# A change to a kernel

A Trainium2 kernel in raw Bass. Each change is traced through the code before it is run; then its result is given, and at the end why.

## The inputs

From the reference program:

~~~python
kernel_name = 'mk_metaformer_d1_conv_nhwc128_9d13c5'
~~~

The reference program's inputs, by name, type and shape:

~~~text
x: float32 [4, 256, 128, 128]
L0_conv_wq: float32 [256, 256]
L0_conv_wk: float32 [256, 256]
L0_conv_wv: float32 [256, 256]
L0_conv_wo: float32 [256, 256]
L0_conv_rq: float32 [16, 16, 128, 128]
L0_conv_rk: float32 [16, 16, 128, 128]
L0_conv_rv: float32 [16, 16, 128, 128]
L0_conv_Gq: float32 [16, 1, 1, 1]
L0_conv_Gk: float32 [16, 1, 1, 1]
L0_conv_Gv1: float32 [16, 1, 1, 1]
L0_conv_Gv2: float32 [16, 1, 1, 1]
L0_ffn_gate_w: float32 [64, 128]
L0_ffn_gate_b: float32 [64]
L0_ffn_weight1: float32 [64, 129, 512]
L0_ffn_weight2: float32 [64, 513, 128]
~~~

## The kernel

This version passes the check below. Parts that the changes do not touch are left out, as marked.

~~~python
from contextlib import ExitStack
import concourse.bass as bass
from concourse import mybir
P = 128
ALU = mybir.AluOpType
ACT = mybir.ActivationFunctionType
BF16 = mybir.dt.bfloat16
F32 = mybir.dt.float32
U32 = mybir.dt.uint32
AX_X = mybir.AxisListType.X
N, C, H, W = 4, 256, 128, 128
NH = 16
HD = C // NH
PIX = H * W
CHALF = C // P
EXPERTS, TOPK, HID = 64, 8, 512
CONV_EPS, TOKEN_EPS = 1e-6, 1e-5
ROOT = float(C) ** -0.25
BANK = 512
LARGEST = 3.4e38
class Scope:
    def __init__(self, nc, ctx, phase):
        self.nc, self.ctx, self.phase = nc, ctx, phase
    def sb(self, name, shape, dt=F32):
        return self.ctx.enter_context(self.nc.sbuf_tensor(f"{self.phase}_{name}", shape, dt))
    def ps(self, name, shape, dt=F32):
        return self.ctx.enter_context(self.nc.psum_tensor(f"{self.phase}_{name}", shape, dt))
    def sem(self, name):
        return self.ctx.enter_context(self.nc.semaphore(f"{self.phase}_{name}"))
# ... lines 30 to 34 left out
def prepare(nc, d):
    with ExitStack() as ctx:
# ... lines 37 to 47 left out
        ident_zero, ident_ready = s.sem("ident_zero"), s.sem("ident_ready")
        w_loaded, gains_loaded = s.sem("w_loaded"), s.sem("gains_loaded")
        w_scaled, w_turned, w_copied, stored_w = s.sem("w_scaled"), s.sem("w_turned"), s.sem("w_copied"), s.sem("stored_w")
        rv_loaded = [s.sem(f"rv_loaded{u}") for u in range(2)]
        rv_turned, rv_copied = s.sem("rv_turned"), s.sem("rv_copied")
        rv_stored = [s.sem(f"rv_stored{u}") for u in range(2)]
        block = ctx.enter_context(nc.Block())
        @block.sync
        def _(sp):
            for m, name in enumerate(("wq", "wk", "wv", "wo")):
                sp.dma_start(w_in[:, m], d[name].rearrange("(a o) c -> o a c", a=CHALF)).then_inc(w_loaded, 16)
            for a in range(CHALF):
                for g in range(P // HD):
                    sp.dma_start(gain_v[g * HD:(g + 1) * HD, a:a + 1],
                                 d["Gv1"][a * (NH // CHALF) + g].rearrange("a b c -> a (b c)").to_broadcast([HD, 1])).then_inc(gains_loaded, 16)
            sp.dma_start(gain_rv[:, :], d["Gv2"].rearrange("h b c e -> (b c e) h").to_broadcast([P, HD])).then_inc(gains_loaded, 16)
            for t, name in enumerate(("Gq", "Gk")):
                sp.dma_start(gain_r[:, t:t + 1], d[name].rearrange("h b c e -> h (b c e)")).then_inc(gains_loaded, 16)
            with sp.Fori(0, NH // 2) as i:
                for u in range(2):
                    sp.wait_ge(rv_turned, 4 * (2 * i + u) + 4)
                    for j in (0, W // 2):
                        sp.dma_start(rv_in[u][j:j + W // 2, :, :], d["rv"][:, bass.ds(2 * i + u, 1), j:j + W // 2].rearrange("c h j w -> (h j) c w")).then_inc(rv_loaded[u], 16)
# ... lines 71 to 78 left out
        def _(act):
            with act.Fori(0, NH // 2) as i:
                for u in range(2):
                    act.wait_ge(rv_copied, 4 * (2 * i + u) + 8)
                    act.dma_start(d["rv_t"][bass.ds(2 * i + u, 1)].rearrange("h w x -> (h w) x"),
                                  rv_out[u][:, :, :].rearrange("w j c -> w (j c)")).then_inc(rv_stored[u], 16)
            for u in range(2):
                act.wait_ge(rv_stored[u], 16 * (NH // 2 + 1))
        @block.vector
        def _(dve):
# ... lines 89 to 91 left out
            dve.wait_ge(gains_loaded, 16 * (CHALF * (P // HD) + 3))
# ... lines 93 to 102 left out
            with dve.Fori(0, NH // 2) as i:
# ... lines 104 to 116 left out
        def _(pe):
# ... lines 118 to 127 left out
            with pe.Fori(0, NH // 2) as i:
                for u in range(2):
                    pe.wait_ge(rv_loaded[u], 32 * i + 32)
# ... lines 131 to 135 left out
ROWS = 8
# ... lines 137 to 139 left out
class LayerNorm:
    TICKS = 8
    def __init__(self, s, eps):
# ... lines 143 to 146 left out
        self.tick, self.squared, self.rooted = s.sem("ln_tick"), s.sem("ln_squared"), s.sem("ln_rooted")
# ... lines 148 to 152 left out
    def centre(self, dve, x, k):
        tick, base = self.tick, self.TICKS * k
        dve.wait_ge(tick, base + 2)
        return dve.tensor_tensor(self.xc[:, :, :], x, self.mean[:, :].unsqueeze(2).broadcast_to([P, GROUPS, W]), ALU.add)
# ... lines 157 to 168 left out
    def scale(self, dve, out, k):
# ... lines 170 to 179 left out
        return dve.tensor_tensor(out, self.xc[:, :, :], self.inv[:, :].unsqueeze(2).broadcast_to([P, GROUPS, W]), ALU.mult)
# ... lines 181 to 188 left out
def project(nc, d):
    with ExitStack() as ctx:
# ... lines 191 to 194 left out
        w_qk = s.sb("w_qk", [P, CHALF, NH, 2, HD])
        w_v = s.sb("w_v", [P, CHALF, C])
        qk_out = [s.sb(f"qk_out{u}", [P, 4, CHUNK]) for u in range(2)]
        v_out = [s.sb(f"v_out{u}", [P, NH, ROWS, HD]) for u in range(2)]
        qk_ps = s.ps("qk_ps", [P, 4, BANK])
        v_ps = s.ps("v_ps", [P, 4, BANK])
        ln = LayerNorm(s, CONV_EPS)
        w_loaded = s.sem("w_loaded")
        x_loaded = [s.sem(f"x_loaded{u}") for u in range(2)]
        centred, xn_ready = s.sem("centred"), s.sem("xn_ready")
        qk_done, qk_read = s.sem("qk_done"), s.sem("qk_read")
        v_done, v_read = s.sem("v_done"), s.sem("v_read")
        stored = [s.sem(f"stored{u}") for u in range(2)]
        v_stored = [s.sem(f"v_stored{u}") for u in range(2)]
# ... lines 209 to 211 left out
        def _(sp):
            for m in range(2):
                for a in range(CHALF):
                    sp.dma_start(w_qk[:, a, :, m, :], d["w_t"][m, a * P:(a + 1) * P, :].rearrange("c (h e) -> c h e", h=NH)).then_inc(w_loaded, 16)
            sp.dma_start(w_v[:, :, :], d["w_t"][2].rearrange("(a c) o -> c a o", a=CHALF)).then_inc(w_loaded, 16)
            sp.sem_inc(centred, 2)
            with sp.Fori(0, N) as n:
                with sp.Fori(0, H // ROWS // 2) as i:
                    for u in range(2):
                        k = n * (H // ROWS) + i * 2 + u
                        sp.wait_ge(centred, k + 1)
                        for a in range(CHALF):
                            sp.dma_start(x[u][:, a * ROWS:(a + 1) * ROWS, :].rearrange("c i w -> c (i w)"),
                                         x_in[bass.ds(n, 1), :, a, bass.ds((i * 2 + u) * CHUNK, CHUNK)].rearrange("n c x -> (n c) x")).then_inc(x_loaded[u], 16)
        @block.vector
        def _(dve):
            dve.sem_inc(v_done, 8)
            def body(k, u, first, last):
                def normalise(m, v):
# ... lines 231 to 234 left out
                    dve.wait_ge(v_done, 4 * m + 4)
                    ln.scale(dve, xn[v][:, :, :].rearrange("c a (i w) -> c (a i) w", w=W), m).then_inc(xn_ready, 1)
                if first:
# ... lines 238 to 242 left out
        def _(act):
            act.sem_inc(v_read, 4)
            act.sem_inc(qk_read, 4)
            for u in range(2):
                act.sem_inc(stored[u], 16)
                act.sem_inc(v_stored[u], 16)
            def body(k, u, first, last):
                def value(b):
                    act.wait_ge(v_done, 4 * k + b + 9)
                    if b == 0:
                        act.wait_ge(v_stored[u], 8 * k - 8 * u + 16)
                    act.activation(v_out[u][:, :, 2 * b:2 * b + 2, :].rearrange("w h i c -> w i h c"),
                                   v_ps[:, b].rearrange("w (i h c) -> w i h c", i=2, h=NH), ACT.Copy).then_inc(v_read, 1)
                def store(m, v):
                    act.wait_ge(qk_read, TILES * m + TILES + 4)
                    act.dma_start(d["qk"][:, bass.ds(m * CHUNK, CHUNK)].rearrange("(t o) x -> o t x", t=4), qk_out[v][:, :, :]).then_inc(stored[v], 16)
                    act.wait_ge(v_read, 4 * m + 8)
                    act.dma_start(d["v_t"][:, :, bass.ds(m * ROWS, ROWS), :].rearrange("h w i c -> w h (i c)"),
                                  v_out[v][:, :, :, :].rearrange("w h i c -> w h (i c)")).then_inc(v_stored[v], 16)
                if first:
# ... lines 263 to 265 left out
                for j in range(TILES):
                    act.wait_ge(qk_done, TILES * k + j + 1)
                    at = (j // 4) * BANK
                    act.activation(qk_out[u][:, j % 4, at:at + BANK], qk_ps[:, j % 4], ACT.Copy).then_inc(qk_read, 1)
                    if j == 1 and not first:
                        store(k - 1, 1 - u)
# ... lines 272 to 279 left out
                value(3)
                if last:
                    store(k, u)
            pipelined(act, NCHUNK, body)
            for u in range(2):
                act.wait_ge(stored[u], 16 * (NCHUNK // 2 + 1))
                act.wait_ge(v_stored[u], 16 * (NCHUNK // 2 + 1))
        @block.tensor
        def _(pe):
            pe.wait_ge(w_loaded, 80)
            with pe.Fori(0, NCHUNK // 2) as i:
                for u in range(2):
                    k = 2 * i + u
                    pe.wait_ge(xn_ready, k + 1)
                    for sub in range(2):
                        for j in range(4):
                            pe.wait_ge(qk_read, TILES * k + 4 * sub + j + 1)
                            for a in range(CHALF):
                                last = pe.matmul(qk_ps[:, j], w_qk[:, a, 4 * j:4 * j + 4].rearrange("c h t e -> c (h t e)"), xn[u][:, a, sub * BANK:(sub + 1) * BANK],
                                                 start=a == 0, stop=a == CHALF - 1)
                            last.then_inc(qk_done, 1)
                        for b in (2 * sub, 2 * sub + 1):
                            pe.wait_ge(v_read, 4 * k + b + 1)
                            for r in range(2):
                                row = 2 * b + r
                                for a in range(CHALF):
                                    last = pe.matmul(v_ps[:, b, r * C:(r + 1) * C], xn[u][:, a, row * W:(row + 1) * W], w_v[:, a, :],
                                                     start=a == 0, stop=a == CHALF - 1)
                            last.then_inc(v_done, 1)
IU = 64
HU = H // IU
UPH = N * HU
UNITS = NH * UPH
BUFS = 4
G = 4
# ... lines 315 to 325 stand in the diff
        s = Scope(nc, ctx, "att")
        rs = s.sb("rs", [P, JG, W])
        gain = s.sb("gain", [P, 1])
# ... lines 329 to 362 stand in the diff
            att_v_out = d["att_v"].rearrange("n c (i w) -> n c i w", w=W)
            def load_relative(h, a):
                for g in range(G):
                    for t in range(2):
                        at = slice(32 * g + HD * t, 32 * g + HD * t + HD)
                        j = g * JG + a * (JG // 2)
                        sp.dma_start(rs[at, a * (JG // 2):(a + 1) * (JG // 2), :].rearrange("c j w -> c (j w)"),
                                     tables[t][:, bass.ds(h, 1), j:j + JG // 2, :].rearrange("c h j w -> (c h) (j w)")).then_inc(rs_loaded[a], 16)
            def load_gain(h):
                for g in range(G):
                    for t in range(2):
                        at = slice(32 * g + HD * t, 32 * g + HD * t + HD)
                        sp.dma_start(gain[at, :], d["gain_t"][t, bass.ds(h, 1)].to_broadcast([HD, 1])).then_inc(gain_loaded, 16)
            def load_qk(h, k):
                pixel = (k // HU) * PIX + (k % HU) * IU * W
                for g in range(G):
                    sp.dma_start(qk[k % 2][32 * g:32 * g + 32, :, :],
                                 d["qk"][bass.ds(h * 32, 32), pixel:pixel + IU * W].rearrange("r (i w) -> r i w", w=W)[:, :, g * JG:(g + 1) * JG]).then_inc(qk_loaded[k % 2], 16)
            def load_own(h, k, half):
                pixel = (k // HU) * PIX + (k % HU) * IU * W + half * HROWS * W
                for t in range(2):
                    for g in range(G):
# ... lines 385 to 406 stand in the diff
                return (h, k + ahead) if k + ahead < UPH else (h + 1, k + ahead - UPH)
            def unit(h, k, u, started, left):
# ... lines 409 to 437 stand in the diff
            for k in range(2):
                load_qk(0, k)
            for half in range(2):
                load_own(0, 0, half)
            for k in range(UPH):
# ... lines 443 to 548 stand in the diff
            def read_relative(u, v, t):
                act.wait_ge(rel_done, ROUNDS * u + t + 1)
                if t == 0:
                    later(act, r_done, FILLS * (u - BUFS + 1))
# ... lines 553 to 559 stand in the diff
                for r in range(PR):
# ... lines 561 to 626 stand in the diff
                    dve.wait_ge(rel_read, ROUNDS * u + ROUNDS)
# ... lines 628 to 667 stand in the diff
            def scale_relative(h, a):
                half = slice(a * (JG // 2), (a + 1) * (JG // 2))
                pool.wait_ge(rs_loaded[a], 128 * h + 128)
# ... lines 671 to 685 stand in the diff
            with pool.Fori(0, NH - 1) as h:
                head(h, False)
            head(NH - 1, True)
def combine(nc, d):
    with ExitStack() as ctx:
        s = Scope(nc, ctx, "comb")
        PER = H // ROWS
        sum_v = [s.sb(f"sum_v{u}", [P, CHALF, CHUNK]) for u in range(2)]
        sum_r = [s.sb(f"sum_r{u}", [P, CHALF, STORES_R, ROWS, JT]) for u in range(2)]
        x = [s.sb(f"x{u}", [P, CHALF, CHUNK]) for u in range(2)]
        att = [s.sb(f"att{u}", [P, CHALF, CHUNK]) for u in range(2)]
        x1 = [s.sb(f"x1{u}", [P, CHALF, CHUNK]) for u in range(2)]
        tn = [s.sb(f"tn{u}", [P, GROUPS, W]) for u in range(2)]
        tnt = s.sb("tnt", [P, 4, BANK])
        logits = s.sb("logits", [P, P, H])
        wo = s.sb("wo", [P, CHALF, C])
        gate = s.sb("gate", [EXPERTS, W])
        gate_t = s.sb("gate_t", [P, EXPERTS])
        gate_b = s.sb("gate_b", [P, 1])
        ident = s.sb("ident", [P, P])
        top = s.sb("top", [P, TOPK])
        top_at = s.sb("top_at", [P, TOPK], U32)
        neg = s.sb("neg", [P, 1])
        expsum = s.sb("expsum", [P, 1])
        y_ps = s.ps("y_ps", [P, 4, BANK])
        t_ps = s.ps("t_ps", [P, 2, BANK])
        l_ps = s.ps("l_ps", [P, 2, BANK])
        ln = LayerNorm(s, TOKEN_EPS)
        consts_loaded, ident_zero, ident_ready, gate_turned, gate_ready = (s.sem(n) for n in ("consts_loaded", "ident_zero", "ident_ready", "gate_turned", "gate_ready"))
        loaded = [s.sem(f"loaded{u}") for u in range(2)]
        att_ready, y_done, x1_ready, centred, tn_ready = (s.sem(n) for n in ("att_ready", "y_done", "x1_ready", "centred", "tn_ready"))
        turned, tnt_ready, l_done, l_ready = (s.sem(n) for n in ("turned", "tnt_ready", "l_done", "l_ready"))
        x1_stored = [s.sem(f"x1_stored{u}") for u in range(2)]
        cleared, topped, found, negated, summed, cand_stored = (s.sem(n) for n in ("cleared", "topped", "found", "negated", "summed", "cand_stored"))
        block = ctx.enter_context(nc.Block())
        x_in, x1_out = (d[n].rearrange("n (a c) i w -> n c a (i w)", a=CHALF) for n in ("x", "out"))
        DMAS = 2 + 2 + 2
        def images(eng, body, after=None):
# ... lines 724 to 734 left out
        def _(sp):
# ... lines 736 to 739 left out
            with sp.Fori(0, N) as n:
                with sp.Fori(0, PER // 2) as i:
                    for u in range(2):
                        at = 2 * i + u
                        k = n * PER + at
                        sp.wait_ge(att_ready, 2 * k + 2)
                        for a in range(CHALF):
                            sp.dma_start(sum_v[u][:, a, :], d["att_v"].rearrange("n (a c) x -> n a c x", a=CHALF)[bass.ds(n, 1), a, :, bass.ds(at * CHUNK, CHUNK)]
                                         .rearrange("n c x -> (n c) x")).then_inc(loaded[u], 16)
                            sp.dma_start(sum_r[u][:, a].rearrange("c g i j -> c g (i j)"),
                                         d["att_r"].rearrange("n (a c) g i j -> n a c g (i j)", a=CHALF)[bass.ds(n, 1), a, :, :, bass.ds(at * ROWS * JT, ROWS * JT)]
                                         .rearrange("n c g x -> (n c) g x")).then_inc(loaded[u], 16)
                        sp.wait_ge(x1_ready, 4 * k + 4)
                        for a in range(CHALF):
                            sp.dma_start(x[u][:, a, :], x_in[bass.ds(n, 1), :, a, bass.ds(at * CHUNK, CHUNK)]
# ... lines 755 to 769 left out
        def _(pe):
# ... lines 771 to 784 left out
            def body(k, u, place):
# ... lines 786 to 791 left out
                for q in range(4):
                    pe.wait_ge(tnt_ready, 4 * k + q + 1)
                    a, rows = q // 2, range(4 * (q % 2), 4 * (q % 2) + 4)
                    for r, i in enumerate(rows):
# ... lines 796 to 798 left out
                for sub in range(2):
                    pe.wait_ge(l_ready, 2 * k + sub + 1)
                    for a in range(CHALF):
                        last = pe.matmul(l_ps[a * EXPERTS:(a + 1) * EXPERTS, sub], gate_t[:, :], tnt[:, 2 * a + sub, :], start=True, stop=True,
                                         tile_position=(0, a * EXPERTS))
# ... lines 804 to 806 left out
        def _(dve):
# ... lines 808 to 810 left out
            def residual(k, u, half_k):
                for b in range(4):
# ... lines 813 to 817 left out
                    at = slice(sub * BANK, (sub + 1) * BANK)
                    dve.tensor_tensor(x1[u][:, o, at], y_ps[:, b], x[u][:, o, at], ALU.add).then_inc(x1_ready, 1)
            def body(k, u, place):
# ... lines 821 to 823 left out
                rows = x1[u][:, :, :].rearrange("c a (i w) -> c (a i) w", w=W)
                ln.mean_of(dve, rows, k)
                ln.centre(dve, rows, k).then_inc(centred, 1)
# ... lines 827 to 831 left out
            def best(n):
                dve.wait_ge(l_ready, 2 * PER * n + 2 * PER + 2)
                dve.wait_ge(cand_stored, 48 * n + 48)
                dve.memset(neg[:, :], 0.0).then_inc(cleared, 1)
                every = logits[:, :, :].rearrange("p c i -> p (c i)")
                dve.max(top[:, :], every).then_inc(topped, 1)
                dve.wait_ge(cleared, n + 1)
# ... lines 839 to 843 left out
        def _(act):
# ... lines 845 to 851 left out
            def keep(k):
                for sub in range(2):
                    act.wait_ge(l_done, 2 * k + sub + 3)
                    row = (k % PER) * ROWS + 4 * sub
                    act.activation(logits[:, :, bass.ds(row, 4)].rearrange("p c i -> p i c"), l_ps[:, sub].rearrange("p (i c) -> p i c", i=4),
                                   ACT.Identity, bias=gate_b[:, :]).then_inc(l_ready, 1)
            def body(k, u, place):
# ... lines 859 to 862 left out
                for a in range(CHALF):
                    act.dma_start(x1_out[bass.ds(k // PER, 1), :, a, bass.ds((k % PER) * CHUNK, CHUNK)].rearrange("n c x -> (n c) x"),
                                  x1[u][:, a, :]).then_inc(x1_stored[u], 16)
                for q in range(4):
# ... lines 867 to 869 left out
                    act.activation(tnt[:, q], t_ps[:, q % 2], ACT.Copy).then_inc(tnt_ready, 1)
                if place == PER - 1:
                    keep(k)
            def exponentials(n):
# ... lines 874 to 876 left out
                act.activation(every, every, ACT.Exp, bias=neg[:, :], accum_out=expsum[:, :]).then_inc(summed, 1)
                act.wait_ge(summed, n + 1)
                for name, tile in (("cand", top), ("cand_at", top_at), ("cand_sum", expsum)):
                    act.dma_start(d[name][bass.ds(n, 1)].rearrange("n p k -> (n p) k"), tile[:, :]).then_inc(cand_stored, 16)
# ... lines 881 to 885 left out
SLOTS = N * TOPK // 2
COLS = TOPK // 2
TOKENS = N * C * H
SKIP = 2 * TOKENS
def experts(nc, d):
    with ExitStack() as ctx:
# ... lines 892 to 913 left out
        rows = s.sb("rows", [P, SLOTS, W])
# ... lines 915 to 941 left out
        m = {n: s.sem(n) for n in names}
        w_loaded = [s.sem(f"w_loaded{u}") for u in range(2)]
# ... lines 944 to 946 left out
        def _(sp):
            for a in range(2):
                at = slice(a * TOPK, (a + 1) * TOPK)
                half = slice(a * EXPERTS, (a + 1) * EXPERTS)
                sp.dma_start(cand[:, :, at], d["cand"][:, half, :].rearrange("n e k -> e n k")).then_inc(m["loaded"], 16)
                sp.dma_start(cand_at[:, :, at], d["cand_at"][:, half, :].rearrange("n e k -> e n k")).then_inc(m["loaded"], 16)
                sp.dma_start(cand_sum[:, :, a:a + 1], d["cand_sum"][:, half, :].rearrange("n e k -> e n k"), allow_slow_non_contiguous=True).then_inc(m["loaded"], 16)
# ... lines 954 to 956 left out
            with sp.Fori(0, EXPERTS // GE // 2) as i:
                for u in range(2):
                    sp.wait_ge(m["out_done"], 2 * i + u + 1)
                    sp.dma_start(w1[u][:, :, :], d["weight1"][bass.ds((2 * i + u) * GE, GE), 0:W, :].rearrange("e x h -> x e h")).then_inc(w_loaded[u], 16)
                    sp.dma_start(w2[u][:, :, :], d["weight2"][bass.ds((2 * i + u) * GE, GE), 0:HID, :].rearrange("e (p c) o -> p e (c o)", c=HC)).then_inc(w_loaded[u], 16)
        @block.gpsimd
        def _(pool):
# ... lines 964 to 976 left out
            for c in range(SLOTS):
                pool.indirect_dma_start(out=rows[:, c, :], out_offset=None, in_=table,
                                        in_offset=bass.IndirectOffsetOnAxis(ap=index_u[:, c:c + 1], axis=0)).then_inc(m["gathered"], 16)
# ... lines 980 to 986 left out
        def _(dve):
# ... lines 988 to 999 left out
            dve.tensor_tensor(off[:, :, 2:], best[:, :, :], best[:, :, 0:1].broadcast_to([EXPERTS, N, TOPK]), ALU.subtract).then_inc(m["offs"], 1)
            done(dve.tensor_copy(cand_tok[:, :, :], cand_at[:, :, :]))
            for n in range(N):
                for a in range(2):
                    at = slice(a * TOPK, (a + 1) * TOPK)
# ... lines 1005 to 1014 left out
            dve.tensor_copy(spread[:, :, :], index[:, :].unsqueeze(2).broadcast_to([P, SLOTS, P])).then_inc(m["spread_ready"], 1)
# ... lines 1016 to 1028 left out
            ln.centre(dve, rows[:, :, :], 0).then_inc(m["centred"], 1)
# ... lines 1030 to 1178 left out
~~~

## The check

Each version is built for the chip and then run in the instruction-level simulator with its race detector on. The run must end, and the outputs must be finite and agree with the reference within bounds. A version can fail by a data race, a semaphore race, a deadlock, NaN or inf, wrong values, a read of memory that it has not written, or a refusal by the build. The simulator fills memory that was never written with NaN and refuses most reads of bytes that still belong to an earlier tile. The race detector takes semaphore waits and drains, with what follows from them, as order. Queue order serves between TensorE's matmuls and transposes, except in the row-tile case below; on another engine it does not order a compute instruction's write after an earlier compute instruction's read, whatever the distance. It also counts as data races, when nothing orders them, two engines on one PSUM bank and 32-partition quadrant, reads included; two matmuls from different row tiles of one tiling mode into one bank and quadrant; and two Pool instructions in which different Q7 cores both read or both write the same 16 partitions, the cores being counted from each operand's start partition. A wait on an engine's compute instruction covers its earlier compute instructions. Most reads of SBUF or PSUM bytes last written under another tensor's name are refused, padding included.

## Change 1, to the kernel above

~~~diff
--- before.py
+++ after.py
@@ -315,11 +315,14 @@
 JG = W // G
 JB = BANK // IU
 ROUNDS = JG // JB
-PR = 8
+PR = 4
 PIECES = IU // PR
+SR = 8
+SPIECES = IU // SR
 FILLS = IU // 16
 HROWS = IU // 2
-JT = JG
+JT = JG // 2
+STORES_G = JG // JT
 STORES_R = W // JT
 def attend(nc, d):
     with ExitStack() as ctx:
@@ -329,34 +332,38 @@
         qk = [s.sb(f"qk{b}", [P, IU, JG]) for b in range(2)]
         own = [s.sb(f"own{b}", [P, 2, HROWS // G, W]) for b in range(2)]
         rv = s.sb("rv", [P, W, HD])
-        vt = s.sb("vt", [P, IU, HD])
+        vt = [s.sb(f"vt{a}", [P, HROWS, HD]) for a in range(2)]
         scores = [s.sb(f"scores{v}", [P, IU, W]) for v in range(BUFS)]
-        att_v = s.sb("att_v", [P, FILLS, 4, W])
-        att_r = s.sb("att_r", [P, IU, JT])
+        att_v = [s.sb(f"att_v{a}", [P, FILLS // 2, 4, W]) for a in range(2)]
+        att_r = [s.sb(f"att_r{a}", [P, IU, JT]) for a in range(2)]
         negmax, total, inverse = ([s.sb(f"{n}{v}", [P, IU]) for v in range(BUFS)] for n in ("negmax", "total", "inverse"))
         ps = s.ps("ps", [P, 8, BANK])
         rs_loaded = [s.sem(f"rs_loaded{a}") for a in range(2)]
         rs_ready = [s.sem(f"rs_ready{a}") for a in range(2)]
         qk_loaded = [s.sem(f"qk_loaded{b}") for b in range(2)]
         own_loaded = [s.sem(f"own_loaded{b}") for b in range(2)]
-        gain_loaded, rv_loaded, v_loaded = (s.sem(n) for n in ("gain_loaded", "rv_loaded", "v_loaded"))
-        rel_done, own_done, rel_read, added = (s.sem(n) for n in ("rel_done", "own_done", "rel_read", "added"))
-        begun, exped, summed, inverted, normed = (s.sem(n) for n in ("begun", "exped", "summed", "inverted", "normed"))
-        v_done, r_done, v_read_act, v_read_dve, r_read = (s.sem(n) for n in ("v_done", "r_done", "v_read_act", "v_read_dve", "r_read"))
-        v_stored, r_stored = s.sem("v_stored"), s.sem("r_stored")
+        v_loaded = [s.sem(f"v_loaded{a}") for a in range(2)]
+        rv_loaded = [s.sem(f"rv_loaded{b}") for b in range(FILLS)]
+        gain_loaded = s.sem("gain_loaded")
+        rel_done, own_done, rel_read, begun, added = (s.sem(n) for n in ("rel_done", "own_done", "rel_read", "begun", "added"))
+        exped, summed, inverted, normed = (s.sem(n) for n in ("exped", "summed", "inverted", "normed"))
+        v_done, r_done, v_read, r_read = (s.sem(n) for n in ("v_done", "r_done", "v_read", "r_read"))
+        v_stored = [s.sem(f"v_stored{a}") for a in range(2)]
+        r_stored = [s.sem(f"r_stored{a}") for a in range(2)]
         block = ctx.enter_context(nc.Block())
         def later(eng, semaphore, value):
             if not (isinstance(value, int) and value <= 0):
                 eng.wait_ge(semaphore, value)
         def units(eng, unit):
             for u in range(BUFS):
-                unit(u, u, u == 0, False, False)
+                unit(u, u, True, True, u >= 1, u >= 2)
             with eng.Fori(1, UNITS // BUFS - 1) as i:
                 for v in range(BUFS):
-                    unit(BUFS * i + v, v, False, False, False)
+                    unit(BUFS * i + v, v, True, True, True, True)
             for v in range(BUFS):
-                unit(UNITS - BUFS + v, v, False, v == BUFS - 1, False)
-            unit(UNITS, 0, False, True, True)
+                unit(UNITS - BUFS + v, v, True, v < BUFS - 1, True, True)
+            unit(UNITS, 0, False, False, True, True)
+            unit(UNITS + 1, 1, False, False, False, True)
         @block.sync
         def _(sp):
             tables = (d["rq"], d["rk"])
@@ -385,22 +392,22 @@
                         rows = d["qk"][bass.ds(h * 32 + t * HD, HD), pixel:pixel + HROWS * W].rearrange("r (a x) -> r a x", a=HROWS // 16)
                         sp.dma_start(own[half][32 * g:32 * g + HD, t, :, :].rearrange("r (a i) w -> r a (i w)", i=4),
                                      rows[:, :, 4 * g * W:(4 * g + 4) * W]).then_inc(own_loaded[half], 16)
-            def load_v(h, k):
-                row = (k // HU) * H + (k % HU) * IU
-                sp.dma_start(vt[:, :, :].rearrange("w i c -> w (i c)"),
-                             d["v_t"][bass.ds(h, 1), :, row:row + IU, :].rearrange("h w i c -> (h w) (i c)")).then_inc(v_loaded, 16)
-            def load_rv(h):
-                sp.dma_start(rv[:, :, :].rearrange("w j c -> w (j c)"), d["rv_t"][bass.ds(h, 1)].rearrange("h w x -> (h w) x")).then_inc(rv_loaded, 16)
-            def store(h, k, u):
+            def load_v(h, k, a):
+                row = (k // HU) * H + (k % HU) * IU + a * HROWS
+                sp.dma_start(vt[a][:, :, :].rearrange("w i c -> w (i c)"),
+                             d["v_t"][bass.ds(h, 1), :, row:row + HROWS, :].rearrange("h w i c -> (h w) (i c)")).then_inc(v_loaded[a], 16)
+            def load_rv(h, b):
+                sp.dma_start(rv[:, :, :].rearrange("w (g j) c -> w g (j c)", g=G)[:, :, b * JB * HD:(b + 1) * JB * HD],
+                             d["rv_t"][bass.ds(h, 1)].rearrange("h w (g x) -> (h w) g x", g=G)[:, :, b * JB * HD:(b + 1) * JB * HD]).then_inc(rv_loaded[b], 16)
+            def store(h, k, u, a):
                 n, row = k // HU, (k % HU) * IU
-                sp.wait_ge(v_read_act, 2 * u + 2)
-                sp.wait_ge(v_read_dve, 2 * u + 2)
+                sp.wait_ge(v_read, FILLS * u + 2 * a + 2)
                 for g in range(G):
-                    sp.dma_start(att_v_out[n, bass.ds(h * HD, HD), row:row + IU, :].rearrange("c (x g) w -> c x g w", g=G)[:, :, g, :],
-                                 att_v[32 * g:32 * g + HD, :, :, :].rearrange("c b r w -> c (b r) w")).then_inc(v_stored, 16)
-                sp.wait_ge(r_read, FILLS * u + FILLS)
+                    sp.dma_start(att_v_out[n, bass.ds(h * HD, HD), row + a * HROWS:row + (a + 1) * HROWS, :].rearrange("c (x g) w -> c x g w", g=G)[:, :, g, :],
+                                 att_v[a][32 * g:32 * g + HD, :, :, :].rearrange("c b r w -> c (b r) w")).then_inc(v_stored[a], 16)
+                sp.wait_ge(r_read, FILLS * u + 2 * a + 2)
                 for g in range(G):
-                    sp.dma_start(d["att_r"][n, bass.ds(h * HD, HD), g, row:row + IU, :], att_r[32 * g:32 * g + HD, :, :]).then_inc(r_stored, 16)
+                    sp.dma_start(d["att_r"][n, bass.ds(h * HD, HD), g * STORES_G + a, row:row + IU, :], att_r[a][32 * g:32 * g + HD, :, :]).then_inc(r_stored[a], 16)
             def before(h, k, ago):
                 return (h, k - ago) if k >= ago else (h - 1, k - ago + UPH)
             def after(h, k, ahead):
@@ -409,29 +416,38 @@
                 if started >= 1:
                     sp.wait_ge(own_done, PIECES * u)
                     load_own(h, k, 1)
-                if started >= 2:
-                    store(*before(h, k, 2), u - 2)
-                if started >= 1:
-                    ph, pk = before(h, k, 1)
-                    later(sp, v_done, FILLS * (u - 1))
-                    load_v(ph, pk)
-                    if pk == 0:
-                        later(sp, r_done, FILLS * (u - 1))
-                        load_rv(ph)
                 if left >= 2:
                     sp.wait_ge(rel_done, ROUNDS * u + ROUNDS)
                     load_qk(*after(h, k, 2))
-                fresh = left >= 2 and k == UPH - 2
-                if fresh:
+                if started >= 3:
+                    store(*before(h, k, 3), u - 3, 1)
+                if started >= 2:
+                    later(sp, v_done, FILLS * (u - 2))
+                    ph, pk = before(h, k, 2)
+                    load_v(ph, pk, 1)
+                    if pk == 0:
+                        later(sp, r_done, FILLS * (u - 2))
+                        load_rv(ph, 2)
+                        load_rv(ph, 3)
+                if k == UPH - 1 and left >= 1:
+                    load_relative(h + 1, 1)
+                if k == UPH - 2 and left >= 2:
                     load_gain(h + 1)
                     sp.wait_ge(rel_done, ROUNDS * u + ROUNDS + ROUNDS // 2)
                     load_relative(h + 1, 0)
                 if left >= 1:
                     sp.wait_ge(own_done, PIECES * u + PIECES // 2)
                     load_own(*after(h, k, 1), 0)
-                if fresh:
-                    sp.wait_ge(rel_done, ROUNDS * u + 2 * ROUNDS)
-                    load_relative(h + 1, 1)
+                if started >= 2:
+                    store(*before(h, k, 2), u - 2, 0)
+                if started >= 1:
+                    ph, pk = before(h, k, 1)
+                    later(sp, v_done, FILLS * (u - 2) + FILLS // 2)
+                    load_v(ph, pk, 0)
+                    if pk == 0:
+                        later(sp, r_done, FILLS * (u - 2) + FILLS // 2)
+                        load_rv(ph, 0)
+                        load_rv(ph, 1)
             load_gain(0)
             for a in range(2):
                 load_relative(0, a)
@@ -443,106 +459,104 @@
                 unit(0, k, k, k, 2)
             with sp.Fori(1, NH - 1) as h:
                 for k in range(UPH):
-                    unit(h, k, UPH * h + k, 2, 2)
+                    unit(h, k, UPH * h + k, 3, 2)
             for k in range(UPH):
-                unit(NH - 1, k, UPH * (NH - 1) + k, 2, UPH - 1 - k)
-            store(NH - 1, UPH - 2, UNITS - 2)
+                unit(NH - 1, k, UPH * (NH - 1) + k, 3, UPH - 1 - k)
+            store(NH - 1, UPH - 3, UNITS - 3, 1)
+            sp.wait_ge(v_done, FILLS * (UNITS - 2))
+            load_v(NH - 1, UPH - 2, 1)
+            store(NH - 1, UPH - 2, UNITS - 2, 0)
+            sp.wait_ge(v_done, FILLS * (UNITS - 2) + FILLS // 2)
+            load_v(NH - 1, UPH - 1, 0)
+            store(NH - 1, UPH - 2, UNITS - 2, 1)
             sp.wait_ge(v_done, FILLS * (UNITS - 1))
-            load_v(NH - 1, UPH - 1)
-            store(NH - 1, UPH - 1, UNITS - 1)
-            sp.wait_ge(v_stored, 64 * UNITS)
-            sp.wait_ge(r_stored, 64 * UNITS)
+            load_v(NH - 1, UPH - 1, 1)
+            for a in range(2):
+                store(NH - 1, UPH - 1, UNITS - 1, a)
+            for a in range(2):
+                sp.wait_ge(v_stored[a], 64 * UNITS)
+                sp.wait_ge(r_stored[a], 64 * UNITS)
         @block.tensor
         def _(pe):
-            def relative(u, b, t):
-                if t == 0:
-                    pe.wait_ge(qk_loaded[b], 64 * (u // 2) + 64)
-                    later(pe, r_read, FILLS * (u - 2))
-                    later(pe, v_read_act, 2 * (u - 2))
-                    later(pe, v_read_dve, 2 * (u - 2))
-                else:
-                    pe.wait_ge(rel_read, ROUNDS * u + t)
-                if t % (ROUNDS // 2) == 0:
-                    pe.wait_ge(rs_ready[t // (ROUNDS // 2)], u // UPH + 1)
-                for jj in range(JB):
-                    for g in range(G):
-                        last = pe.matmul(ps[:, 4 + g, jj * IU:(jj + 1) * IU], rs[32 * g:32 * g + 32, t * JB + jj, :],
-                                         qk[b][32 * g:32 * g + 32, :, t * JB + jj], start=True, stop=True, tile_position=(32 * g, 0))
-                last.then_inc(rel_done, 1)
+            def relative(u, b, t, quarters):
+                if 0 in quarters:
+                    if t == 0:
+                        pe.wait_ge(qk_loaded[b], 64 * (u // 2) + 64)
+                    if t % (ROUNDS // 2) == 0:
+                        pe.wait_ge(rs_ready[t // (ROUNDS // 2)], u // UPH + 1)
+                    later(pe, rel_read, ROUNDS * u + t)
+                for x in quarters:
+                    for jj in range(x * JB // 4, (x + 1) * JB // 4):
+                        for g in range(G):
+                            last = pe.matmul(ps[:, 2 + g, jj * IU:(jj + 1) * IU], rs[32 * g:32 * g + 32, t * JB + jj, :],
+                                             qk[b][32 * g:32 * g + 32, :, t * JB + jj], start=True, stop=True, tile_position=(32 * g, 0))
+                if 3 in quarters:
+                    last.then_inc(rel_done, 1)
             def own_scores(u, p):
-                half, block16 = p // (PIECES // 2), (p % (PIECES // 2)) // 2
+                half, g = p // (PIECES // 2), p % G
                 if p % (PIECES // 2) == 0:
                     pe.wait_ge(own_loaded[half], 128 * u + 128)
                 later(pe, added, PIECES * u + p - 1)
-                for r in range(4):
-                    for gg in range(2):
-                        g = 2 * (p % 2) + gg
-                        at = block16 * 4 + r
-                        last = pe.matmul(ps[:, g, r * W:(r + 1) * W], own[half][32 * g:32 * g + HD, 1, at, :], own[half][32 * g:32 * g + HD, 0, at, :],
-                                         start=True, stop=True, tile_position=(32 * g, 0))
+                for r in range(PR):
+                    at = (p // G) % (HROWS // 16) * PR + r
+                    last = pe.matmul(ps[:, p % 2, r * W:(r + 1) * W], own[half][32 * g:32 * g + HD, 1, at, :], own[half][32 * g:32 * g + HD, 0, at, :],
+                                     start=True, stop=True, tile_position=(32 * g, 0))
                 last.then_inc(own_done, 1)
-            def sums_with_v(u, v, b, bank):
-                if b == 0:
-                    pe.wait_ge(v_loaded, 16 * u + 16)
-                pe.wait_ge(normed, PIECES * u + 2 * b + 2)
-                for r in range(4):
+            def sums_with_v(u, v, b, quarters):
+                if 0 in quarters:
+                    if b % (FILLS // 2) == 0:
+                        pe.wait_ge(v_loaded[b // (FILLS // 2)], 16 * u + 16)
+                    pe.wait_ge(normed, SPIECES * u + 2 * b + 2)
+                    later(pe, v_read, FILLS * u + b)
+                for r in quarters:
                     for g in range(G):
                         i = 16 * b + 4 * r + g
-                        last = pe.matmul(ps[32 * g:32 * g + HD, bank, r * W:(r + 1) * W], vt[:, i, :], scores[v][:, i, :],
+                        last = pe.matmul(ps[32 * g:32 * g + HD, 6, r * W:(r + 1) * W], vt[i // HROWS][:, i % HROWS, :], scores[v][:, i, :],
                                          start=True, stop=True, tile_position=(0, 32 * g))
-                last.then_inc(v_done, 1)
-            def sums_with_r(u, v, b, bank):
-                if b == 0:
-                    pe.wait_ge(rv_loaded, (u // UPH) * 16 + 16)
-                    pe.wait_ge(normed, PIECES * u + PIECES)
-                for jj in range(JB):
-                    for g in range(G):
-                        last = pe.matmul(ps[32 * g:32 * g + HD, bank, jj * IU:(jj + 1) * IU], rv[:, g * JG + b * JB + jj, :], scores[v][:, :, g * JG + b * JB + jj],
-                                         start=True, stop=True, tile_position=(0, 32 * g))
-                last.then_inc(r_done, 1)
-            def unit(u, v, first, last, gone):
-                ahead, o = not last, (v + 1) % 2
-                if not gone:
-                    own_scores(u, 0)
-                    if isinstance(u, int) and u < 2:
-                        pe.wait_ge(rel_read, ROUNDS * (u + 1))
+                if 3 in quarters:
+                    last.then_inc(v_done, 1)
+            def sums_with_r(u, v, b, quarters):
+                if 0 in quarters:
+                    pe.wait_ge(rv_loaded[b], (u // UPH) * 16 + 16)
+                    if b == 0:
+                        pe.wait_ge(normed, SPIECES * u + SPIECES)
+                    later(pe, r_read, FILLS * u + b)
+                for x in quarters:
+                    for jj in range(x * JB // 4, (x + 1) * JB // 4):
+                        for g in range(G):
+                            j = g * JG + b * JB + jj
+                            last = pe.matmul(ps[32 * g:32 * g + HD, 7, jj * IU:(jj + 1) * IU], rv[:, j, :], scores[v][:, :, j],
+                                             start=True, stop=True, tile_position=(0, 32 * g))
+                if 3 in quarters:
+                    last.then_inc(r_done, 1)
+            def unit(u, v, now, ahead, late, sums):
+                b, o = (v - 2) % BUFS, (v + 1) % 2
+                for t in range(FILLS):
+                    if now:
+                        own_scores(u, 4 * t)
                     if ahead:
-                        relative(u + 1, o, 0)
-                    own_scores(u, 1)
+                        relative(u + 1, o, t, (0, 1))
+                    if sums:
+                        sums_with_v(u - 2, b, t, (0, 1))
+                    if now:
+                        own_scores(u, 4 * t + 1)
                     if ahead:
-                        relative(u + 1, o, 1)
-                    own_scores(u, 2)
-                    own_scores(u, 3)
+                        relative(u + 1, o, t, (2,))
+                    if sums:
+                        sums_with_r(u - 2, b, t, (0,))
+                        sums_with_v(u - 2, b, t, (2, 3))
+                    if now:
+                        own_scores(u, 4 * t + 2)
                     if ahead:
-                        relative(u + 1, o, 2)
-                    own_scores(u, 4)
-                    own_scores(u, 5)
-                    if ahead:
-                        relative(u + 1, o, 3)
-                    own_scores(u, 6)
-                    own_scores(u, 7)
-                if not first:
-                    b = (v - 1) % BUFS
-                    if ahead:
-                        pe.wait_ge(rel_read, ROUNDS * (u + 2))
-                    else:
-                        pe.wait_ge(v_read_act, 2 * (u - 1))
-                        pe.wait_ge(v_read_dve, 2 * (u - 1))
-                        pe.wait_ge(r_read, FILLS * (u - 1))
-                    sums_with_v(u - 1, b, 0, 4)
-                    sums_with_r(u - 1, b, 0, 5)
-                    sums_with_r(u - 1, b, 1, 6)
-                    sums_with_v(u - 1, b, 1, 7)
-                    pe.wait_ge(v_read_act, 2 * (u - 1) + 1)
-                    sums_with_v(u - 1, b, 2, 4)
-                    pe.wait_ge(r_read, FILLS * (u - 1) + 1)
-                    sums_with_r(u - 1, b, 2, 5)
-                    pe.wait_ge(r_read, FILLS * (u - 1) + 2)
-                    sums_with_r(u - 1, b, 3, 6)
-                    pe.wait_ge(v_read_dve, 2 * (u - 1) + 1)
-                    sums_with_v(u - 1, b, 3, 7)
+                        relative(u + 1, o, t, (3,))
+                    if sums:
+                        sums_with_r(u - 2, b, t, (1, 2))
+                    if now:
+                        own_scores(u, 4 * t + 3)
+                    if sums:
+                        sums_with_r(u - 2, b, t, (3,))
             for t in range(ROUNDS):
-                relative(0, 0, t)
+                relative(0, 0, t, (0, 1, 2, 3))
             units(pe, unit)
         @block.scalar
         def _(act):
@@ -553,7 +567,7 @@
                     later(act, v_done, FILLS * (u - BUFS + 1))
                 for gg in range(2):
                     last = act.activation(scores[v][:, :, :].rearrange("w i (g j) -> w i g j", g=G)[:, :, 2 * gg:2 * gg + 2, t * JB:(t + 1) * JB],
-                                          ps[:, 4 + 2 * gg:4 + 2 * gg + 2, :].rearrange("w g (j i) -> w i g j", i=IU), ACT.Copy)
+                                          ps[:, 2 + 2 * gg:4 + 2 * gg, :].rearrange("w g (j i) -> w i g j", i=IU), ACT.Copy)
                 last.then_inc(rel_read, 1)
             def exp_piece(u, v, p):
                 act.wait_ge(added, PIECES * u + p + 1)
@@ -561,66 +575,40 @@
                     i = p * PR + r
                     last = act.activation(scores[v][:, i, :], scores[v][:, i, :], ACT.Exp, bias=negmax[v][:, i:i + 1], scale=-1.0)
                 last.then_inc(exped, 1)
-            def read_v(u, b, bank):
-                act.wait_ge(v_done, FILLS * u + b + 1)
-                if b == 0:
-                    later(act, v_stored, 64 * u)
-                act.activation(att_v[:, b].rearrange("p r w -> p (r w)"), ps[:, bank, :], ACT.Copy).then_inc(v_read_act, 1)
-            def read_r(u, b, bank):
+            def read_r(u, b):
                 act.wait_ge(r_done, FILLS * u + b + 1)
-                if b == 0:
-                    later(act, r_stored, 64 * u)
-                act.activation(att_r[:, :, b * JB:(b + 1) * JB], ps[:, bank, :].rearrange("p (j i) -> p i j", i=IU), ACT.Copy).then_inc(r_read, 1)
-            def unit(u, v, first, last, gone):
-                b, o = (v - 1) % BUFS, (v + 1) % BUFS
-                if not first:
-                    exp_piece(u - 1, b, 6)
-                if not last:
-                    read_relative(u + 1, o, 0)
-                if not first:
-                    exp_piece(u - 1, b, 7)
-                if not last:
-                    read_relative(u + 1, o, 1)
-                if not gone:
-                    exp_piece(u, v, 0)
-                if not last:
-                    read_relative(u + 1, o, 2)
-                if not gone:
-                    exp_piece(u, v, 1)
-                if not last:
-                    read_relative(u + 1, o, 3)
-                if not gone:
-                    exp_piece(u, v, 2)
-                    exp_piece(u, v, 3)
-                if not first:
-                    read_v(u - 1, 0, 4)
-                    read_r(u - 1, 0, 5)
-                if not gone:
-                    exp_piece(u, v, 4)
-                if not first:
-                    read_r(u - 1, 1, 6)
-                    read_v(u - 1, 2, 4)
-                if not gone:
-                    exp_piece(u, v, 5)
-                if not first:
-                    read_r(u - 1, 2, 5)
-                    read_r(u - 1, 3, 6)
+                if b % 2 == 0:
+                    later(act, r_stored[b // 2], 64 * u)
+                act.activation(att_r[b // 2][:, :, (b % 2) * JB:(b % 2 + 1) * JB], ps[:, 7, :].rearrange("p (j i) -> p i j", i=IU), ACT.Copy).then_inc(r_read, 1)
+            BEHIND = 2
+            def unit(u, v, now, ahead, late, sums):
+                for p in range(PIECES):
+                    if p < BEHIND:
+                        if late:
+                            exp_piece(u - 1, (v - 1) % BUFS, PIECES - BEHIND + p)
+                    elif now:
+                        exp_piece(u, v, p - BEHIND)
+                    if p % 4 == 3:
+                        if ahead:
+                            read_relative(u + 1, (v + 1) % BUFS, p // 4)
+                        if sums:
+                            read_r(u - 2, p // 4)
             for t in range(ROUNDS):
                 read_relative(0, 0, t)
             units(act, unit)
         @block.vector
         def _(dve):
-            def sums(u, v, p):
-                rows = slice(p * PR, (p + 1) * PR)
-                dve.wait_ge(exped, PIECES * u + p + 1)
+            def sums_of(u, v, k):
+                rows = slice(k * SR, (k + 1) * SR)
+                dve.wait_ge(exped, PIECES * u + 2 * k + 2)
                 dve.tensor_reduce(total[v][:, rows], scores[v][:, rows, :], AX_X, ALU.add).then_inc(summed, 1)
-                dve.wait_ge(summed, PIECES * u + p + 1)
+                dve.wait_ge(summed, SPIECES * u + k + 1)
                 dve.reciprocal(inverse[v][:, rows], total[v][:, rows]).then_inc(inverted, 1)
-            def read_v(u, b, bank):
+            def read_v(u, b):
                 dve.wait_ge(v_done, FILLS * u + b + 1)
-                if b == 1:
-                    later(dve, v_stored, 64 * u)
-                dve.tensor_copy(att_v[:, b].rearrange("p r w -> p (r w)"), ps[:, bank, :]).then_inc(v_read_dve, 1)
+                if b % 2 == 0:
+                    later(dve, v_stored[b // 2], 64 * u)
+                dve.tensor_copy(att_v[b // 2][:, b % 2].rearrange("p r w -> p (r w)"), ps[:, 6, :]).then_inc(v_read, 1)
             def add_and_largest(u, v, p):
                 dve.wait_ge(own_done, PIECES * u + p + 1)
                 if p == 0:
@@ -628,40 +616,22 @@
                 dve.sem_inc(begun, 1)
                 for r in range(PR):
                     i = p * PR + r
-                    last = dve.tensor_tensor_reduce(out=scores[v][:, i, :], in0=ps[:, 2 * (p % 2) + r // 4, (r % 4) * W:(r % 4 + 1) * W], in1=scores[v][:, i, :],
+                    last = dve.tensor_tensor_reduce(out=scores[v][:, i, :], in0=ps[:, p % 2, r * W:(r + 1) * W], in1=scores[v][:, i, :],
                                                     scale=-1.0, scalar=LARGEST, op0=ALU.add, op1=ALU.min, accum_out=negmax[v][:, i:i + 1])
                 last.then_inc(added, 1)
-            def unit(u, v, first, last, gone):
-                b = (v - 1) % BUFS
-                if not first:
-                    sums(u - 1, b, 4)
-                if not gone:
-                    add_and_largest(u, v, 0)
-                    add_and_largest(u, v, 1)
-                if not first:
-                    sums(u - 1, b, 5)
-                if not gone:
-                    add_and_largest(u, v, 2)
-                    add_and_largest(u, v, 3)
-                if not first:
-                    sums(u - 1, b, 6)
-                if not gone:
-                    add_and_largest(u, v, 4)
-                    add_and_largest(u, v, 5)
-                if not first:
-                    sums(u - 1, b, 7)
-                if not gone:
-                    add_and_largest(u, v, 6)
-                    add_and_largest(u, v, 7)
-                    sums(u, v, 0)
-                    sums(u, v, 1)
-                if not first:
-                    read_v(u - 1, 1, 7)
-                if not gone:
-                    sums(u, v, 2)
-                    sums(u, v, 3)
-                if not first:
-                    read_v(u - 1, 3, 7)
+            BEHIND = 2
+            def unit(u, v, now, ahead, late, sums):
+                for p in range(PIECES):
+                    if now:
+                        add_and_largest(u, v, p)
+                    if sums and p % 4 == 2:
+                        read_v(u - 2, p // 4)
+                    if p % 2 == 1:
+                        k = p // 2 - BEHIND
+                        if k >= 0 and now:
+                            sums_of(u, v, k)
+                        elif k < 0 and late:
+                            sums_of(u - 1, (v - 1) % BUFS, SPIECES + k)
             units(dve, unit)
         @block.gpsimd
         def _(pool):
@@ -671,15 +641,17 @@
                 pool.wait_ge(gain_loaded, 128 * h + 128)
                 pool.tensor_tensor(rs[:, half, :], rs[:, half, :], gain[:, :].unsqueeze(2).broadcast_to([P, JG // 2, W]), ALU.mult).then_inc(rs_ready[a], 1)
             def normalise(u, v, p):
-                rows = slice(p * PR, (p + 1) * PR)
-                pool.wait_ge(inverted, PIECES * u + p + 1)
-                pool.tensor_tensor(scores[v][:, rows, :], scores[v][:, rows, :], inverse[v][:, rows].unsqueeze(2).broadcast_to([P, PR, W]),
+                rows = slice(p * SR, (p + 1) * SR)
+                pool.wait_ge(inverted, SPIECES * u + p + 1)
+                pool.tensor_tensor(scores[v][:, rows, :], scores[v][:, rows, :], inverse[v][:, rows].unsqueeze(2).broadcast_to([P, SR, W]),
                                    ALU.mult).then_inc(normed, 1)
             def head(h, last):
                 for k in range(UPH):
-                    for p in range(PIECES):
-                        if k == UPH - 2 and not last and p in (2, 4):
-                            scale_relative(h + 1, p // 2 - 1)
+                    for p in range(SPIECES):
+                        if k == UPH - 2 and not last and p == 6:
+                            scale_relative(h + 1, 0)
+                        if k == UPH - 1 and not last and p == 2:
+                            scale_relative(h + 1, 1)
                         normalise(UPH * h + k, k % BUFS, p)
             for a in range(2):
                 scale_relative(0, a)
~~~

### Trace

1. Hunks in order.
   - Constants: PR 8→4 (PIECES 16), new SR 8 (SPIECES 8), JT 32→16, STORES_G 2 (STORES_R 8).
   - Tensors: `vt`, `att_v`, `att_r` each split into two halves. `v_loaded`, `v_stored`, `r_stored` become pairs, `rv_loaded` becomes four, and `v_read` replaces two semaphores. `units` gains flags and a second trailing unit.
   - SP: loads, stores and their waits per half, with sums now two units behind.
   - Tail: stores and loads per half.
   - PE: own scores in banks 0-1, relative in 2-5, v sums in 6, r sums in 7, issued in quarters.
   - ACT: relative read from banks 2-5, `read_r` from bank 7, exp by 16 pieces.
   - DVE: `read_v` from bank 6, own from banks 0-1, sums by SR.
   - Pool: `normalise` by SR, and `scale_relative` moved to (k=6,p=6) and (k=7,p=2).

2. Space. `vt` was 64·16·4 = 4096 bytes and is now 2·2048. `att_v` stays 8192 and `att_r` stays 2·64·16·4 = 8192. The total is unchanged at 16384·3 + 4 + 8192 + 4096 + 131072 + 8192 + 8192 + 3072 = 211972 bytes, under about 212,800. About 32 semaphores are in use.

3. Own scores. Does row 4p+r match the load? `load_own` places row half·32+16a+4g+i at `own[half][32g.., t, 4a+i]`. Piece p=13 has half=1, g=1, (13//4)%2=1, `at`=4+r, so row 32+16+4+r = 52+r = 4·13+r. Bank p%2 holds one row tile per piece. Piece p waits `later(pe, added, PIECES * u + p - 1)`, which means piece p-2, the previous user of that bank, has been read by DVE. No pair of row tiles meets in the bank unordered.

4. Relative. Bank 2+g always receives row group g. `later(pe, rel_read, ROUNDS * u + t)` covers the previous round's read. ACT slices `2 + 2 * gg:4 + 2 * gg` give banks 2,3 and 4,5. The increment stands on the last quarter only, and the Trainium skill (tensor engine page) states that matmuls complete in program order. Closed.

5. SP reloads. In SP unit u, `load_v(ph, pk, 1)` is for unit u-2 and waits v_done ≥ 4(u-2), so unit u-3 is finished. `load_v(.., 0)` is for unit u-1 and waits 4(u-2)+2, so fills 0 and 1 of unit u-2 are done. The rv quarters follow the same rule with r_done. Own halves wait 16u and 16u+8.
   `load_relative(h + 1, 1)` has no wait of its own. At k=7, however, `sp.wait_ge(rel_done, ROUNDS * u + ROUNDS)` has just passed for the same u, and that covers the head's last use of rs. Closed.

6. Stores. Half a of unit m needs v_read and r_read ≥ 4m+2a+2. DVE writes fill b only after v_stored[b//2] ≥ 64m, and ACT does likewise with r_stored. Each half gets 4·16 = 64 per unit. In DRAM, slot g·2+a of width 16 covers j = 32g+16a, consistent with 128/16 = 8 slots. The code in `combine` that adds the slots is left out.

7. Can the pipeline stall? Take unit u.
   - PE issues own 0, relative 0, v(0,1), own 1, relative, r(0), v(2,3), own 2, and so on. DVE does add 0, add 1, `sums_of(u-1,6)`, add 2, `read_v(u-2,0)`, add 3. v_done for fill 0 comes before own 3 on PE, and own 3 needs only added 16u+2, which DVE posts before `read_v`.
   - ACT does exp 14 and 15 of u-1, then exp 0 and 1 of u, then relative 0, then `read_r`. r quarter 3 follows own 3, whose guard is met.
   - `sums_with_r` needs all eight normed of u-2. Their last sums occur in DVE unit u-1 at p=1 and p=3.
   - Pool's `scale_relative(h+1,1)` sits before normalise p=2 of unit 8h+7. It needs pieces up to k=1 there, while PE wants rs_ready[1] only at t=2, after pieces 0-7 were issued.
   No cycle appears.

8. First trips of the v sum. Unit u=2 runs `sums_with_v(0, 0, 0, ...)`: `ps[32 * g:32 * g + HD, 6, r * W:(r + 1) * W]` with stationary `vt[..][:, i % HROWS, :]`, so M = HD = 16. The written partitions of bank 6 are 0-15, 32-47, 64-79 and 96-111. The reader is `dve.tensor_copy(att_v[b // 2][:, b % 2]..., ps[:, 6, :])`, all 128 partitions. Who wrote partitions 16-31 of bank 6 under `att_ps`?
   - Relative writes M=128 but only to banks 2+g = 2..5.
   - Own scores write M=128 but only to banks 0 and 1.
   - r sums write bank 7, again 16 partitions per quadrant.
   - No engine in `attend` sets the rest: the whole function stands in the diff or the printed lines, and none holds a memset of `ps`.
   Before the change, relative used `ps[:, 4 + g, ...]`, banks 4-7 over all 128 partitions, and v and r used those same banks afterwards. The full-height read therefore found bytes written earlier in `attend`. The move to separate banks removes that writer.

9. Could the 16-row matmul fill the quadrant anyway? The Trainium skill (PSUM page) says that on inactive partitions of a written quadrant the bit is set and the data is untouched. Partitions 16-31 therefore keep whatever the earlier phase left. `project` wrote eight banks under `qk_ps` and `v_ps`, so those bytes, if written at all, belong to another tensor's name, and the check refuses such a read, padding included.

10. Bank 7 has the same flaw. `act.activation(att_r[b // 2]..., ps[:, 7, :]...)` reads 128 partitions where only `ps[32 * g:32 * g + HD, 7, ...]` was written. The stores take only `[32 * g:32 * g + HD]`, so the stray rows would never reach an output. That does not matter, because the read itself is what is refused.

11. Other orders on banks 6 and 7: fill b waits v_read or r_read ≥ 4u+b, so no bank conflict precedes the read. Pool's SR slices are 8 rows with inverse rows written by `sums_of`. No earlier failure was found.

12. Forecast: the build completes and the pipeline runs into unit 2. There DVE's first `read_v` of bank 6 or ACT's first `read_r` of bank 7 reads partitions 16-31 of each quadrant, which nothing in `attend` has written. This holds on every schedule, so a refused read of unwritten or foreign memory comes first.

Verdict before the run: it reads memory that it has not written, or goes out of bounds (chance of passing: 4 in 100).

### Result

The version read memory that it had not written, or went out of bounds.

~~~text
RuntimeError: Attempt to read data for psum tensor att_ps (id: 5) accessed memory that's potentially conflicting with
  - proj_v_ps (line 27, 
~~~

## Trying a fix

Steps 8 to 10 found it. `att_ps` (id 5) is `ps`, read at full height in bank 6 or 7. `proj_v_ps` is `v_ps` of `project`, and line 27 is the allocation in `Scope.ps`; the message is cut there. Both banks need a first write under `att_ps`.

~~~diff
--- before.py
+++ after.py
@@ -633,4 +633,5 @@
                         elif k < 0 and late:
                             sums_of(u - 1, (v - 1) % BUFS, SPIECES + k)
+            dve.memset(ps[:, 6:8, :], 0.0)
             units(dve, unit)
         @block.gpsimd
~~~

The memset writes all 128 partitions of banks 6 and 7 under `att_ps`. It precedes every `inverted` increment, and `normed`, `v_done` and `r_done` carry that order to PE, ACT and the later DVE read. Every sum has `start=True`, so the zeros add nothing. No tensor or semaphore is added. The remaining risk is a fault that the early stop hid, such as the 8-slot sum in left-out lines of `combine`. Chance of passing: 87 in 100.

The patched version passed the check.

The pass confirms that first writing banks 6 and 7 at full height removes the refusal; the patched version was not run on a chip. The memset makes that read legal for the check and keeps every line of the change, at the cost of one more DVE instruction. "Both banks need a first write under `att_ps`" is too strong: both readers could instead copy 16 partitions per quadrant. The forecast's remark on `combine` rested on left-out lines.

## Why change 1 failed

The rule that decides is the check's: most reads of SBUF or PSUM bytes last written under another tensor's name are refused, padding included. Before the change, relative scores wrote banks 4-7 at full height, and the sums and their copies used the same banks afterwards. The change moved those writes to `2 + g`.

A chip would likely be unharmed (not run): the PSUM page says untouched partitions keep their data, and the stores take only `[32 * g:32 * g + HD]`, so the stale rows never leave. For results the memset only satisfies the checker.

The trace in hindsight. The forecast was right, and for the right cause. Step 8 decided it: it compared the 16-row matmuls with the 128-partition reads, and found that relative scores had moved to banks 2 to 5. Step 9 then ruled out that a matmul fills the rest of its quadrant.

The message settles step 9's "if written at all": the bytes belonged to `proj_v_ps`. Which of bank 6 and bank 7 was read first, left open in step 12, stays open. Step 6 marked the slot addition in `combine` as left out; the pass of the patched version, which leaves the stores as they were, supports it. The same pass supports the stall reasoning of step 7.

To carry over. When a change moves matmul outputs to PSUM banks of their own, compare the partitions each matmul writes with those each copy reads; a full-height read may have relied on a wider write that has just moved to another bank.
